# A change to a kernel

A Trainium2 kernel in raw Bass. Each change is traced through the code before it is run; then its result is given, and at the end why.

## The inputs

From the reference program:

~~~python
kernel_name = 'mk_seq_preln_d4_jaxref_r8_87b3b8'
~~~

The reference program's inputs, by name, type and shape:

~~~text
L0_attn_x: float32 [1, 2048, 128]
L0_attn_Wq: float32 [128, 128]
L0_attn_bq: float32 [128]
L0_attn_Wk: float32 [128, 128]
L0_attn_bk: float32 [128]
L0_attn_Wv: float32 [128, 128]
L0_attn_bv: float32 [128]
L0_attn_Wo: float32 [128, 128]
L0_attn_bo: float32 [128]
L0_ffn_W1: float32 [512, 128]
L0_ffn_W2: float32 [128, 512]
L0_ffn_ln_g: float32 [128]
L0_ffn_ln_b: float32 [128]
L0_ffn_router_W: float32 [64, 128]
L0_ffn_router_b: float32 [64]
L0_ffn_raw_U: float32 [64, 128]
L0_ffn_raw_V: float32 [64, 128]
L0_ffn_gamma: float32 [1, 1, 128]
L1_attn_Wq: float32 [128, 128]
L1_attn_bq: float32 [128]
L1_attn_Wk: float32 [128, 128]
L1_attn_bk: float32 [128]
L1_attn_Wv: float32 [128, 128]
L1_attn_bv: float32 [128]
L1_attn_Wo: float32 [128, 128]
L1_attn_bo: float32 [128]
L1_ffn_w1: float32 [128, 512]
L1_ffn_b1: float32 [512]
L1_ffn_w2: float32 [512, 128]
L1_ffn_b2: float32 [128]
L2_attn_Wq: float32 [128, 1024]
L2_attn_Wk: float32 [128, 256]
L2_attn_Wv: float32 [128, 256]
L2_attn_Wo: float32 [1024, 128]
L2_ffn_gate_w: float32 [128, 8]
L2_ffn_w1: float32 [8, 128, 512]
L2_ffn_b1: float32 [8, 512]
L2_ffn_w2: float32 [8, 512, 128]
L2_ffn_b2: float32 [8, 128]
L2_ffn_gamma: float32 [128]
L2_ffn_beta: float32 [128]
L3_attn_w_att_val: float32 [16, 8, 8]
L3_attn_wv_w: float32 [128, 128]
L3_attn_wv_b: float32 [128]
L3_attn_out_w: float32 [128, 128]
L3_attn_out_b: float32 [128]
L3_ffn_norm_scale: float32 [128]
L3_ffn_gate_w: float32 [128, 8]
L3_ffn_gate_b: float32 [8]
L3_ffn_mlp1_w: float32 [8, 128, 512]
L3_ffn_mlp1_b: float32 [8, 512]
L3_ffn_mlp2_w: float32 [8, 256, 128]
L3_ffn_mlp2_b: float32 [8, 128]
~~~

## The kernel

This version passes the check below. Parts that the changes do not touch are left out, as marked.

~~~python
from contextlib import ExitStack
import numpy as np
import concourse.bass as bass
from concourse import mybir
ALU = mybir.AluOpType
ACT = mybir.ActivationFunctionType
AX = mybir.AxisListType
F32 = mybir.dt.float32
BF16 = mybir.dt.bfloat16
F16 = mybir.dt.float16
P = 128
S = 2048
H = 16
CW = 512
CH = S // CW
# ... lines 16 to 22 left out
def stage_semaphores(nc, ctx, name):
# ... lines 24 to 27 left out
    def sem(n):
        taken.append(nc.alloc_semaphore(f"{name}_{n}"))
        return taken[-1]
    ctx.callback(clear)
    return sem
def after(eng, sem, value):
    if not (isinstance(value, int) and value <= 0):
        eng.wait_ge(sem, value)
class Shape:
    def __init__(self, wide, scale, ident, group, blocks, dtype, v_cols, v_dims, order, max_row0, max_scale,
                 max_banks, out_bank0, out_banks, o_rows, q_loads, k_loads):
        self.wide = wide
        self.scale = scale
# ... lines 41 to 56 left out
def attention_core(nc, psum, cfg, q_ring, k_res, xn, w_v, v_width, v_all, load_k, load_q, store_o, name):
    with ExitStack() as ctx:
        def sb(n, shape, dt):
            return ctx.enter_context(nc.sbuf_tensor(f"{name}_{n}", shape, dt))
        sem = stage_semaphores(nc, ctx, name)
# ... lines 62 to 115 left out
        def _(pe):
            def max_tile(hm, qt, c, early=False):
# ... lines 118 to 120 left out
                after(pe, max_taken, n - (CH if early else reuse(c)) + 1)
# ... lines 122 to 128 left out
            def turn_max(hm):
                pe.wait_ge(head_max, hm + 1)
                if cfg.wide:
                    after(pe, sum_copied, hm - 1)
                nc.tensor.transpose(psum[0:TT, TURN_BANK, 0:P], neg_max[:, :],
                                    cfg.ident[:, :]).then_inc(max_turned, 1)
            def score_tile(h, kt, c):
# ... lines 136 to 138 left out
                after(pe, exp_done, n - CH + 1)
# ... lines 140 to 146 left out
            def pv(h, kt, first):
                if kt == 0 and first == 0:
                    pe.wait_ge(v_head_ready, h + 1)
                    after(pe, out_copied, h)
# ... lines 151 to 191 left out
            for qt in range(TT):
                for c in range(CH):
                    max_tile(0, qt, c, early=True)
                after(pe, v_copied, qt - 1)
# ... lines 196 to 220 left out
        def _(act):
# ... lines 222 to 224 left out
            def head(h):
                for kt in range(TT):
                    for c in range(CH):
                        act.wait_ge(scores_ready, h * (TT * CH) + (CH * kt + c + 1))
                        if c == 0 and not (isinstance(h, int) and h == 0 and kt < 2):
# ... lines 230 to 234 left out
                        nc.scalar.activation(probs[:, CH * (kt % 2) + c, :], psum[:, c, :], ACT.Exp,
                                             scale=cfg.scale).then_inc(exp_done, 1)
# ... lines 237 to 239 left out
        def add_up(eng, engine, h, kt, c, added):
            if kt == 0:
                return
            if kt == 1 and c % 2 == 0:
                after(eng, sum_ready, h)
            eng.wait_ge(exp_done, h * (TT * CH) + (CH * kt + c + 1))
            after(eng, added, h * (2 * (TT - 1)) + 2 * (kt - 2) + c % 2 + 1)
            before = probs[:, c, :] if kt == 1 else sums[:, c, :]
            engine.tensor_tensor(sums[:, c, :], before, probs[:, CH * (kt % 2) + c, :], ALU.add).then_inc(added, 1)
        @block.vector
        def _(dve):
            def take_max(hm, qt, c, early=False):
                n = hm * (TT * CH) + (CH * qt + c)
                dve.wait_ge(max_ready, n + 1)
                if qt == 0 and c == 0:
                    after(dve, head_max, hm)
                nc.vector.reduce_max(tile_max[:, CH * qt + c:CH * qt + c + 1],
                                     psum[:, max_bank(c, early), :], AX.X).then_inc(max_taken, 1)
                if qt == TT - 1 and c == CH - 1:
                    dve.wait_ge(max_taken, n + 1)
                    after(dve, max_turned, hm)
# ... lines 261 to 263 left out
            def copy_row(hm):
                dve.wait_ge(max_turned, hm + 1)
                after(dve, split_step, hm * 5)
                nc.vector.tensor_copy(max_row[:, :], psum[0:TT, TURN_BANK, 0:P]).then_inc(max_copied, 1)
            def copy_out(h):
                dve.wait_ge(pv_done, (h + 1) * TT)
                after(dve, out_stored, h * (16 * CH))
                nc.vector.tensor_copy(out_sb[:, :, :], psum[:, cfg.out_bank0:cfg.out_bank0 + cfg.out_banks, :]
                                      ).then_inc(out_copied, 1)
            def copy_sum(h):
                dve.wait_ge(sum_ready, h + 1)
                after(dve, sum_stored, h * 16)
# ... lines 276 to 315 left out
        def _(pool):
# ... lines 317 to 324 left out
            def fill_v(h):
                after(pool, pv_done, h * TT)
# ... lines 327 to 329 left out
            def split_max(hm):
                k = hm * 5
                pool.wait_ge(max_copied, hm + 1)
                after(pool, max_rows_in, hm * 48)
                nc.gpsimd.tensor_tensor(max_parts[:, 0, :], max_row[:, :], scale_row[:, :],
                                        ALU.mult).then_inc(split_step, 1)
                nc.gpsimd.tensor_tensor(max_rest[:, :], max_row[:, :], scale_row[:, :],
                                        ALU.mult).then_inc(split_step, 1)
# ... lines 338 to 365 left out
        def _(sp):
            def put_max_rows(hm):
                sp.wait_ge(split_step, (hm + 1) * 5)
                for j in range(3):
                    dst = q_ring[cfg.max_row0 + j:cfg.max_row0 + j + 1,
                                 bass.ds((hm % 4) * (cfg.blocks * S) + (cfg.blocks - 1) * S, S)]
                    sp.dma_start(dst, max_parts[:, j, :]).then_inc(max_rows_in, 16)
            def q_in(h):
                after(sp, exp_done, (h - 3) * (TT * CH))
                after(sp, q_loaded, h * (16 * cfg.q_loads))
# ... lines 376 to 406 left out
def attend(nc, psum, ident, xn, w_v, v_width, v_all, q_ring, k_res, q_dram, k_dram, o_dram, wide, scale, name):
    if wide:
        order = [("max", 0), ("score", 0), ("score", 1), ("max", 1), ("score", 2), ("score", 3), ("max", 2),
                 ("pv", 0), ("max", 3), ("pv", 2)]
        cfg = Shape(wide=True, scale=scale, ident=ident, group=4, blocks=2, dtype=F16, v_cols=64, v_dims=64,
# ... lines 412 to 429 left out
    else:
        order = [("max", 0), ("score", 0), ("score", 1), ("max", 1), ("score", 2), ("score", 3), ("max", 2),
                 ("max", 3), ("pv", 0)]
        cfg = Shape(wide=False, scale=scale, ident=ident, group=1, blocks=1, dtype=BF16, v_cols=32, v_dims=8,
# ... lines 434 to 450 left out
def normalise(nc, psum, name, src, dst, mean_w, pick, eps, centre=True, gain=None, shift=None):
    with ExitStack() as ctx:
        def sb(n, shape, dt=F32):
            return ctx.enter_context(nc.sbuf_tensor(f"{name}_{n}", shape, dt))
        sem = stage_semaphores(nc, ctx, name)
# ... lines 456 to 458 left out
        scale = sb("scale", [P, CW])
# ... lines 460 to 482 left out
        def _(pe):
# ... lines 484 to 492 left out
            for c in range(CH):
                if centre:
                    pe.wait_ge(centred_ready, c + 1)
                nc.tensor.matmul(psum[:, c, :], pick[:, c * P:(c + 1) * P], scale[:, :], start=True,
                                 stop=True).then_inc(picked, 1)
        @block.scalar
        def _(act):
# ... lines 500 to 505 left out
            nc.scalar.activation(spread[:, :], psum[:, VAR_BANK, :], ACT.Sqrt,
                                 bias=eps_col[:, :]).then_inc(spread_ready, 1)
        @block.vector
        def _(dve):
# ... lines 510 to 516 left out
            nc.vector.reciprocal(scale[:, :], spread[:, :]).then_inc(scale_ready, 1)
# ... lines 518 to 521 left out
            for c in range(CH):
                dve.wait_ge(picked, c + 1)
                if gain is None:
                    nc.vector.tensor_tensor(part(dst, c), part(centred, c), psum[:, c, :],
                                            ALU.mult).then_inc(unit_ready, 1)
                else:
                    nc.vector.scalar_tensor_tensor(part(dst, c), part(centred, c), affine[:, 0:1], psum[:, c, :],
                                                   ALU.mult, ALU.mult).then_inc(unit_ready, 1)
            if shift is not None:
                for c in range(CH):
                    dve.wait_ge(unit_ready, c + 1)
                    nc.vector.tensor_scalar(part(dst, c), part(dst, c), affine[:, 1:2], None, ALU.add)
def preset(eng, engine, q_ring, k_res, wide, n, done):
    half = k_res.shape[1] // 2
    q_half = q_ring.shape[1] // 2
    engine.memset(q_ring[:, n * q_half:(n + 1) * q_half].bitcast(F32), 0.0).then_inc(done, 1)
    eng.wait_ge(done, 1)
    if wide:
        for i, at in enumerate(range(n * half + S, (n + 1) * half, 2 * S)):
            engine.memset(k_res[64:P, at:at + S], MAX_UNIT).then_inc(done, 1)
            eng.wait_ge(done, i + 2)
    else:
        engine.memset(k_res[:, n * half:(n + 1) * half].bitcast(F32), ONE_PAIR).then_inc(done, 1)
def project(nc, psum, name, xn, jobs, w_loads, rope, w_v, w_v_dram, rings=None, mean_w=None, exp_scale=None,
# ... lines 546 to 551 left out
    with ExitStack() as ctx:
        def sb(n, shape, dt=F32):
            return ctx.enter_context(nc.sbuf_tensor(f"{name}_{n}", shape, dt))
        sem = stage_semaphores(nc, ctx, name)
# ... lines 556 to 597 left out
        def slot(c, n):
            return (c * J + n) % R if isinstance(c, int) else n % R
        def turns(c, n):
            return (c * J + n) // R if isinstance(c, int) else c * (J // R) + n // R
        def over_values(eng, steps):
            def chunk(c):
                for n in range(J):
                    for do, lag in steps:
                        if not isinstance(c, int) or c * J + n >= lag:
# ... lines 607 to 626 left out
        def _(sp):
            for dst, src in loads:
                sp.dma_start(dst, src).then_inc(w_in, 16)
# ... lines 630 to 642 left out
        def _(pe):
# ... lines 644 to 652 left out
            def matmul(c, n):
                after(pe, turned_done if rope is not None else value_ready, count(c, n - 1))
                x_c = xn[:, bass.ds(c * CW, CW)]
                mm = nc.tensor.matmul(psum[:, n % 2, :], w[:, n, :], x_c, start=True, stop=True)
                if rope is not None:
                    mm = nc.tensor.matmul(psum[:, 2 + n % 2, :], w_turned[:, n, :], x_c, start=True, stop=True)
                mm.then_inc(proj_ready, 1)
            over_values(pe, [(matmul, 0)])
        @block.scalar
        def _(act):
            act.wait_ge(w_in, 16 * len(loads))
            if not narrow:
                nc.scalar.activation(squares[:, :, :], w[:, :, :], ACT.Square).then_inc(squares_ready, 1)
                act.wait_ge(step, 2)
                nc.scalar.activation(bound[:, :], bound[:, :], ACT.Sqrt, scale=2.0 * P * P).then_inc(root_ready, 1)
            def biased(c, n):
                act.wait_ge(proj_ready, count(c, n + 1))
                after(act, low_ready, count(c, n - R + 1))
                nc.scalar.activation(value[:, slot(c, n), :], psum[:, n % 2, :], ACT.Identity,
                                     bias=b[:, n:n + 1]).then_inc(value_ready, 1)
            def high(c, n):
                act.wait_ge(value_ready, count(c, n + 1))
                after(act, stored[slot(c, n)], turns(c, n) * 16)
# ... lines 676 to 681 left out
        def _(dve):
            if rings is not None:
                preset(dve, nc.vector, *rings, not narrow, 0, dve_set)
            if not narrow:
                done = [0]
                def link(ins):
                    done[0] += 1
                    ins.then_inc(step, 1)
                    dve.wait_ge(step, done[0])
# ... lines 691 to 693 left out
                done[0] = 2
# ... lines 695 to 699 left out
                link(nc.vector.tensor_scalar(factor[:, :], unit[:, :], QK_BOUND, None, ALU.mult))
                link(nc.vector.tensor_tensor(both[:, :], factor[:, 0:1], factor[:, 1:2], ALU.mult))
                link(nc.vector.reciprocal(exp_scale[:, :], both[:, :]))
                link(nc.vector.tensor_scalar(exp_scale[:, :], exp_scale[:, :], 0.125, None, ALU.mult))
                for t in (w, w_turned):
                    for k, at in ((0, slice(0, q_jobs)), (1, slice(q_jobs, J))):
                        nc.vector.tensor_scalar(t[:, at, :], t[:, at, :], factor[:, k:k + 1], None,
                                                ALU.mult).then_inc(weights_ready, 1)
# ... lines 708 to 710 left out
            def turn(c, n):
                dve.wait_ge(proj_ready, count(c, n + 1))
                after(dve, value_ready, count(c, n - R + 1))
                at = bass.ds(c * CW, CW)
                for dst, bank, bias, table in ((by_cos, n % 2, b, cos), (by_sin, 2 + n % 2, b_turned, sin)):
                    if narrow:
                        ins = nc.vector.scalar_tensor_tensor(dst[:, slot(c, n), :], psum[:, bank, :],
                                                             bias[:, n:n + 1], table[:, at], ALU.add, ALU.mult)
                    else:
                        ins = nc.vector.tensor_tensor(dst[:, slot(c, n), :], psum[:, bank, :], table[:, at], ALU.mult)
# ... lines 721 to 733 left out
        def _(pool):
            if rings is not None:
                preset(pool, nc.gpsimd, *rings, not narrow, 1, pool_set)
            def add(c, n):
                pool.wait_ge(turned_done, count(c, n + 1))
                after(pool, low_ready, count(c, n - R + 1))
                nc.gpsimd.tensor_tensor(value[:, slot(c, n), :], by_cos[:, slot(c, n), :], by_sin[:, slot(c, n), :],
                                        ALU.add).then_inc(value_ready, 1)
# ... lines 742 to 745 left out
            steps = [(add, 0)] if rope is not None else []
            if narrow:
                steps.append((subtract, 1))
            over_values(pool, steps)
def project_out(nc, psum, name, o_dram, d, w_dram, b_dram, b_v_dram, spread_dram, x):
# ... lines 751 to 753 left out
    with ExitStack() as ctx:
        def sb(n, shape, dt=F32):
            return ctx.enter_context(nc.sbuf_tensor(f"{name}_{n}", shape, dt))
        sem = stage_semaphores(nc, ctx, name)
# ... lines 758 to 776 left out
        y_part = sem("y_part")
# ... lines 778 to 802 left out
        def _(pe):
# ... lines 804 to 810 left out
            def spread_sums(n):
                c, g = units[n]
                after(pe, o_ready, n - 1)
                nc.tensor.matmul(psum[:, n % 2, :], spread[:, g * P:(g + 1) * P],
                                 inverse_row[:, c * CW:(c + 1) * CW], start=True, stop=True).then_inc(spread_ready, 1)
            def out(n):
                c, g = units[n]
                pe.wait_ge(o_ready, n + 1)
                nc.tensor.matmul(psum[:, CH + c, :], w[:, g, :], o_unit[:, n % 2, :],
                                 start=g == 0, stop=g == groups - 1).then_inc(y_part, 1)
# ... lines 821 to 826 left out
        def _(dve):
# ... lines 828 to 831 left out
            else:
                dve.wait_ge(bias_ready, 1)
                dve.wait_ge(consts_in, 16 * n_loads)
                nc.vector.tensor_tensor(b_all[:, :], psum[:, 3, 0:1], b[:, :], ALU.add).then_inc(b_ready, 1)
            n = 0
            for c in range(CH):
                for g in range(groups):
                    dve.wait_ge(o_in[g], 16)
                    dve.wait_ge(spread_ready, n + 1)
                    after(dve, y_part, n - 1)
                    nc.vector.tensor_tensor(o_unit[:, n % 2, :], o[:, g, c * CW:(c + 1) * CW], psum[:, n % 2, :],
                                            ALU.mult).then_inc(o_ready, 1)
                    n += 1
            dve.wait_ge(b_ready, 1)
            for c in range(CH):
                dve.wait_ge(y_part, groups * (c + 1))
                at = slice(c * CW, (c + 1) * CW)
                nc.vector.scalar_tensor_tensor(x[:, at], psum[:, CH + c, :], b_all[:, 0:1], x[:, at],
                                               ALU.add, ALU.add).then_inc(x_ready, 1)
def mlp(nc, psum, name, xn, w1_dram, b1_dram, w2_dram, b2_dram, x):
    HB = 4
    with ExitStack() as ctx:
        def sb(n, shape, dt=F32):
            return ctx.enter_context(nc.sbuf_tensor(f"{name}_{n}", shape, dt))
        sem = stage_semaphores(nc, ctx, name)
        w1 = sb("w1", [P, HB * P])
        w2 = sb("w2", [P, HB, P])
        b1 = sb("b1", [P, HB])
        b2 = sb("b2", [P, 1])
        hidden = sb("hidden", [P, HB, CW])
        w_in = sem("w_in")
        b_clear = sem("b_clear")
        h_ready = sem("h_ready")
        h_done = sem("h_done")
        y_ready = sem("y_ready")
        y_part = sem("y_part")
        x_ready = sem("x_ready")
        loads = [(w1[:, :], w1_dram), (w2[:, :, :], w2_dram)]
        if b1_dram is not None:
            loads += [(b1[:, :], b1_dram), (b2[:, :], b2_dram)]
        block = ctx.enter_context(nc.Block())
        @block.sync
        def _(sp):
            for dst, src in loads:
                sp.dma_start(dst, src).then_inc(w_in, 16)
        @block.tensor
        def _(pe):
            pe.wait_ge(w_in, 16 * len(loads))
            units = [(c, j) for c in range(CH) for j in range(HB)]
            def out(n):
                c, j = units[n]
                pe.wait_ge(h_done, n + 1)
                nc.tensor.matmul(psum[:, CH + c, :], w2[:, j, :], hidden[:, j, :], start=j == 0,
                                 stop=j == HB - 1).then_inc(y_part, 1)
            for n, (c, j) in enumerate(units):
                after(pe, h_done, n - 1)
                nc.tensor.matmul(psum[:, n % 2, :], w1[:, j * P:(j + 1) * P], xn[:, c * CW:(c + 1) * CW],
                                 start=True, stop=True).then_inc(h_ready, 1)
# ... lines 890 to 893 left out
        def _(act):
# ... lines 895 to 898 left out
            for c in range(CH):
                for j in range(HB):
                    act.wait_ge(h_ready, n + 1)
                    after(act, y_part, n - HB + 1)
                    nc.scalar.activation(hidden[:, j, :], psum[:, n % 2, :], ACT.Gelu,
                                         bias=b1[:, j:j + 1]).then_inc(h_done, 1)
                    n += 1
        @block.vector
        def _(dve):
            dve.wait_ge(w_in, 16 * len(loads))
            if b1_dram is None:
                nc.vector.memset(b2[:, :], 0.0).then_inc(y_ready, 1)
                nc.vector.memset(b1[:, :], 0.0).then_inc(b_clear, 1)
                dve.wait_ge(y_ready, 1)
            for c in range(CH):
                dve.wait_ge(y_part, HB * (c + 1))
                at = slice(c * CW, (c + 1) * CW)
                nc.vector.scalar_tensor_tensor(x[:, at], psum[:, CH + c, :], b2[:, 0:1], x[:, at],
                                               ALU.add, ALU.add).then_inc(x_ready, 1)
def route(nc, psum, name, t, w_dram, b_dram, E, gates_t, ident, kind):
    with ExitStack() as ctx:
        def sb(n, shape, dt=F32):
            return ctx.enter_context(nc.sbuf_tensor(f"{name}_{n}", shape, dt))
        sem = stage_semaphores(nc, ctx, name)
# ... lines 923 to 958 left out
        def _(pe):
            pe.wait_ge(w_in, 16 * n_loads)
            for i in range(TT):
                after(pe, logit_taken, i - 3)
# ... lines 963 to 969 left out
        def _(dve):
# ... lines 971 to 976 left out
            for i in range(TT):
# ... lines 978 to 980 left out
                else:
                    ins = nc.vector.tensor_tensor(logits[:, i, :], psum[:, i % 4, 0:E], b[:, :], ALU.add)
# ... lines 983 to 985 left out
            if kind == "latent":
                link(nc.vector.tensor_scalar(t1[:, :, :], logits[:, :, :], 10.0, -10.0, ALU.min, ALU.max))
                link(nc.vector.tensor_scalar(t2[:, :, :], t1[:, :, :], -1.0, None, ALU.mult))
                nc.vector.tensor_tensor(t3[:, :, :], t1[:, :, :], t2[:, :, :], ALU.min).then_inc(act_in, 1)
                dve.wait_ge(act_out, 1)
                link(nc.vector.tensor_scalar(t3[:, :, :], t2[:, :, :], 1.0, None, ALU.add))
                nc.vector.tensor_scalar(logits[:, :, :], t3[:, :, :], -1.0, None, ALU.add).then_inc(act_in, 1)
                dve.wait_ge(act_in, 2)
                link(nc.vector.reciprocal(gates[:, :, :], logits[:, :, :]))
                link(nc.vector.tensor_tensor(logits[:, :, :], t2[:, :, :], gates[:, :, :], ALU.mult))
                dve.wait_ge(act_out, 2)
                link(nc.vector.tensor_tensor(t2[:, :, :], logits[:, :, :], t3[:, :, :], ALU.mult))
                link(nc.vector.tensor_scalar(t3[:, :, :], t1[:, :, :], 0.0, None, ALU.max))
                link(nc.vector.tensor_tensor(t1[:, :, :], t3[:, :, :], t2[:, :, :], ALU.add))
# ... lines 1000 to 1006 left out
                link(nc.vector.tensor_tensor(t2[:, :, :], t1[:, :, :], t3[:, :, :], ALU.mult))
                nc.vector.tensor_reduce(col[:, :], top[:, :, :], AX.X, ALU.add).then_inc(act_in, 1)
                dve.wait_ge(act_in, 3)
                link(nc.vector.tensor_scalar(col2[:, :], col[:, :], 1e-6, None, ALU.add))
                link(nc.vector.reciprocal(col3[:, :], col2[:, :]))
                dve.wait_ge(act_out, 3)
                link(nc.vector.tensor_tensor(col2[:, :], col3[:, :], index_f[:, :, 0], ALU.mult))
                nc.vector.tensor_tensor(gates[:, :, :], t2[:, :, :],
                                        col2[:, :].unsqueeze(2).broadcast_to(full), ALU.mult).then_inc(gates_ready, 1)
            else:
# ... lines 1017 to 1021 left out
                if kind == "probs":
                    link(nc.vector.tensor_reduce(col2[:, :], t2[:, :, :], AX.X, ALU.add))
                    link(nc.vector.reciprocal(col3[:, :], col2[:, :]))
                    link(nc.vector.tensor_tensor(t3[:, :, :], t2[:, :, :],
                                                 col3[:, :].unsqueeze(2).broadcast_to(full), ALU.mult))
# ... lines 1027 to 1040 left out
                link(nc.vector.tensor_tensor(logits[:, :, :], t1[:, :, :], t3[:, :, :], ALU.add))
                link(nc.vector.tensor_tensor(t1[:, :, :], logits[:, :, :], t2[:, :, :], ALU.mult))
                link(nc.vector.tensor_reduce(col2[:, :], t1[:, :, :], AX.X, ALU.add))
                link(nc.vector.reciprocal(col3[:, :], col2[:, :]))
                nc.vector.tensor_tensor(gates[:, :, :], t1[:, :, :],
                                        col3[:, :].unsqueeze(2).broadcast_to(full), ALU.mult).then_inc(gates_ready, 1)
# ... lines 1047 to 1051 left out
        def _(act):
            act.wait_ge(act_in, 1)
            if kind == "latent":
# ... lines 1055 to 1057 left out
                act.wait_ge(act_in, 3)
                nc.scalar.activation(index_f[:, :, 0], col[:, :], ACT.Tanh).then_inc(act_out, 1)
            else:
                nc.scalar.activation(t2[:, :, :], t1[:, :, :], ACT.Exp).then_inc(act_out, 1)
def latent(nc, psum, name, xn, u_t_dram, u_dram, v_dram, gamma_dram, gates_t, x):
    E = 64
    with ExitStack() as ctx:
        def sb(n, shape, dt=F32):
            return ctx.enter_context(nc.sbuf_tensor(f"{name}_{n}", shape, dt))
        sem = stage_semaphores(nc, ctx, name)
        u_t = sb("u_t", [P, E])
        uv = sb("uv", [E, 2, P])
        squares = sb("squares", [E, 2, P])
        length = sb("length", [E, 2])
        root = sb("root", [E, 2])
        inverse = sb("inverse", [E, 2])
        both = sb("both", [E, 1])
        gamma = sb("gamma", [P, 1])
        mixed = sb("mixed", [E, CH, CW])
        w_in = sem("w_in")
        step = sem("step")
        length_ready = sem("length_ready")
        root_ready = sem("root_ready")
        h_ready = sem("h_ready")
        mixed_ready = sem("mixed_ready")
        y_ready = sem("y_ready")
        x_ready = sem("x_ready")
        block = ctx.enter_context(nc.Block())
        @block.sync
        def _(sp):
            for dst, src in ((u_t[:, :], u_t_dram), (uv[:, 0, :], u_dram), (uv[:, 1, :], v_dram),
                             (gamma[:, :], gamma_dram)):
                sp.dma_start(dst, src).then_inc(w_in, 16)
        @block.tensor
        def _(pe):
            pe.wait_ge(w_in, 64)
            for c in range(CH):
                nc.tensor.matmul(psum[0:E, c, :], u_t[:, :], xn[:, c * CW:(c + 1) * CW], start=True,
                                 stop=True).then_inc(h_ready, 1)
            for c in range(CH):
                pe.wait_ge(mixed_ready, c + 1)
                nc.tensor.matmul(psum[:, CH + c, :], uv[:, 1, :], mixed[:, c, :], start=True,
                                 stop=True).then_inc(y_ready, 1)
        @block.scalar
        def _(act):
            act.wait_ge(length_ready, 1)
            nc.scalar.activation(root[:, :], length[:, :], ACT.Sqrt).then_inc(root_ready, 1)
        @block.vector
        def _(dve):
            count = [0]
            def link(ins):
                count[0] += 1
                ins.then_inc(step, 1)
                dve.wait_ge(step, count[0])
            dve.wait_ge(w_in, 64)
            link(nc.vector.tensor_tensor(squares[:, :, :], uv[:, :, :], uv[:, :, :], ALU.mult))
            nc.vector.tensor_reduce(length[:, :], squares[:, :, :], AX.X, ALU.add).then_inc(length_ready, 1)
            dve.wait_ge(root_ready, 1)
            link(nc.vector.tensor_scalar(length[:, :], root[:, :], 1e-6, None, ALU.max))
            link(nc.vector.reciprocal(inverse[:, :], length[:, :]))
            link(nc.vector.tensor_tensor(both[:, :], inverse[:, 0:1], inverse[:, 1:2], ALU.mult))
            for c in range(CH):
                dve.wait_ge(h_ready, c + 1)
                nc.vector.scalar_tensor_tensor(mixed[:, c, :], psum[0:E, c, :], both[:, 0:1],
                                               gates_t[0:E, c * CW:(c + 1) * CW], ALU.mult,
                                               ALU.mult).then_inc(mixed_ready, 1)
            for c in range(CH):
                dve.wait_ge(y_ready, c + 1)
                at = slice(c * CW, (c + 1) * CW)
                nc.vector.scalar_tensor_tensor(x[:, at], psum[:, CH + c, :], gamma[:, 0:1], x[:, at],
                                               ALU.mult, ALU.add).then_inc(x_ready, 1)
def experts(nc, psum, name, t, residual, gates_t, gates_dram, w1_dram, b1_dram, w2_dram, b2_dram, x, kind):
    E, HB = 8, 4
    OB = 4 if kind == "gelu" else 2
    with ExitStack() as ctx:
        def sb(n, shape, dt=F32):
            return ctx.enter_context(nc.sbuf_tensor(f"{name}_{n}", shape, dt))
        sem = stage_semaphores(nc, ctx, name)
        w1 = sb("w1", [P, E, HB * P])
        w2 = sb("w2", [P, E, OB, P])
# ... lines 1138 to 1157 stand in the diff
        bias_ready = sem("bias_ready")
        total_step = sem("total_step")
        extra_ready = sem("extra_ready")
        x_ready = sem("x_ready")
        glu_ready = sem("glu_ready")
        sig_ready = sem("sig_ready")
        lin_ready = sem("lin_ready")
        prod_ready = sem("prod_ready")
        block = ctx.enter_context(nc.Block())
        order = [0, 1, 2, 3] if kind == "gelu" else [0, 2, 1, 3]
        NY = E * OB
        NH = E * HB
        def over_chunks(eng, body):
            body(0)
            with eng.Fori(1, CH) as c:
                body(c)
        @block.sync
        def _(sp):
            sp.dma_start(gates_dram[:, :], gates_t[0:E, :]).then_inc(gates_out, 16)
            sp.dma_start(b1[:, :], b1_dram).then_inc(b_in, 16)
            sp.dma_start(b2[:, :], b2_dram).then_inc(b_in, 16)
            for e in range(E):
                sp.dma_start(w1[:, e, :], w1_dram[:, e, :]).then_inc(w_in[e], 16)
                sp.dma_start(w2[:, e, :, :], w2_dram[:, e, :, :]).then_inc(w_in[e], 16)
            sp.wait_ge(gates_out, 16)
            def chunk(c):
                after(sp, y_taken, c * E)
                sp.dma_start(gate[:, :, :], gates_dram[:, bass.ds(c * CW, CW)].partition_broadcast(P)
                             ).then_inc(gate_in, 16)
            over_chunks(sp, chunk)
        @block.tensor
        def _(pe):
            def out(c, e, j):
# ... lines 1191 to 1198 stand in the diff
                nc.tensor.matmul(psum[:, 6, :], b2[:, :], gates_t[0:E, bass.ds(c * CW, CW)], start=True,
                                 stop=True).then_inc(bias_ready, 1)
                waiting = []
                for e in range(E):
                    pe.wait_ge(w_in[e], 32)
                    for i, j in enumerate(order):
                        k = e * HB + i
# ... lines 1206 to 1212 stand in the diff
                            waiting.append((e, j))
                            if len(waiting) > 2:
                                out(c, *waiting.pop(0))
# ... lines 1216 to 1222 stand in the diff
            over_chunks(pe, chunk)
# ... lines 1224 to 1229 stand in the diff
                        for j in range(HB):
                            n = c * NH + (e * HB + j)
                            act.wait_ge(h_ready, n + 1)
                            after(act, y_part, n - HB + 1)
                            nc.scalar.activation(hidden[:, j, :], psum[:, j, :], ACT.Gelu,
# ... lines 1235 to 1246 stand in the diff
            def take(c, e):
                dve.wait_ge(y_part, c * NY + (e * OB + OB))
                after(dve, total_step, c * E + (e - 1))
                nc.vector.tensor_tensor(gated[:, e % 2, :], psum[:, 4 + e % 2, :], gate[:, e, :],
                                        ALU.mult).then_inc(y_taken, 1)
            def chunk(c):
                at = bass.ds(c * CW, CW)
                dve.wait_ge(bias_ready, c + 1)
                after(dve, total_step, c * E)
                nc.vector.tensor_tensor(extra[:, :], psum[:, 6, :], residual[:, at],
                                        ALU.add).then_inc(extra_ready, 1)
                dve.wait_ge(gate_in, (c + 1) * 16)
# ... lines 1259 to 1284 stand in the diff
            over_chunks(dve, chunk)
        @block.gpsimd
        def _(pool):
            def add_up(c, e):
                pool.wait_ge(y_taken, c * E + (e + 1))
                if e == 0:
                    pool.wait_ge(extra_ready, c + 1)
                    after(pool, x_ready, c)
                    nc.gpsimd.tensor_tensor(total[:, :], extra[:, :], gated[:, 0, :],
                                            ALU.add).then_inc(total_step, 1)
                else:
                    pool.wait_ge(total_step, c * E + e)
                    nc.gpsimd.tensor_tensor(total[:, :], total[:, :], gated[:, e % 2, :],
                                            ALU.add).then_inc(total_step, 1)
            def chunk(c):
# ... lines 1300 to 1310 stand in the diff
                add_up(c, E - 1)
                at = bass.ds(c * CW, CW)
                pool.wait_ge(total_step, (c + 1) * E)
                nc.gpsimd.tensor_tensor(x[:, at], x[:, at], total[:, :], ALU.add).then_inc(x_ready, 1)
            over_chunks(pool, chunk)
def block_stack(nc, a, out):
    with ExitStack() as ctx:
        psum = ctx.enter_context(nc.psum_tensor("psum", [P, 8, CW], F32))
        x = ctx.enter_context(nc.sbuf_tensor("x", [P, S], F32))
        xn = ctx.enter_context(nc.sbuf_tensor("xn", [P, S], F32))
        ident = ctx.enter_context(nc.sbuf_tensor("ident", [P, P], F32))
        mean_w = ctx.enter_context(nc.sbuf_tensor("mean_w", [P, P], F32))
        pick = ctx.enter_context(nc.sbuf_tensor("pick", [P, CH * P], F32))
        loaded = ctx.enter_context(nc.semaphore("loaded"))
        dve_set = ctx.enter_context(nc.semaphore("dve_set"))
        pool_set = ctx.enter_context(nc.semaphore("pool_set"))
        def dram(name, shape, dt=F32):
            return nc.dram_tensor(name, shape, dt).ap()
        def narrow_attention(n, jobs, w_loads, rope, q_ring, k_res, q_dram, k_dram, rings=None):
            o_dram = dram(f"o{n}", (H, 9, S))
            with nc.sbuf_tensor(f"v_all{n}", [P, TT, P], F32) as v_all, \
                    nc.sbuf_tensor(f"w_v{n}", [P, P], F32) as w_v:
                project(nc, psum, f"proj{n}", xn, jobs, w_loads, rope, w_v[:, :], a[f"l{n}_wv"], rings)
                attend(nc, psum, ident, xn, w_v, P, v_all, q_ring, k_res, q_dram, k_dram, o_dram, False,
                       8 ** -0.5, f"att{n}")
            project_out(nc, psum, f"out{n}", o_dram, 8, a[f"l{n}_wo"], a[f"l{n}_bo"], a[f"l{n}_bv"],
                        a["spread_narrow"], x)
        with nc.sbuf_tensor("q_ring", [P, 4 * S], BF16) as q_ring, nc.sbuf_tensor("k_res", [P, H * S], BF16) as k_res:
            with nc.Block() as block:
                @block.sync
                def _(sp):
                    for c in range(CH):
                        at = slice(c * CW, (c + 1) * CW)
                        sp.dma_start(x[:, at], a["x_t"][:, at]).then_inc(loaded, 16)
                    sp.dma_start(ident[:, :], a["identity"]).then_inc(loaded, 16)
                    sp.dma_start(pick[:, :], a["pick"]).then_inc(loaded, 16)
                    sp.wait_ge(loaded, 16 * (CH + 2))
                @block.vector
                def _(dve):
                    nc.vector.memset(mean_w[:, :], 1.0 / P)
                    preset(dve, nc.vector, q_ring, k_res, False, 0, dve_set)
                @block.gpsimd
                def _(pool):
                    preset(pool, nc.gpsimd, q_ring, k_res, False, 1, pool_set)
            normalise(nc, psum, "norm0a", x, xn, mean_w, pick, 1e-5)
            q, k = dram("q0", (3, P, S), BF16), dram("k0", (3, P, S), BF16)
            narrow_attention(0, [(a["l0_bq"], None, q), (a["l0_bk"], None, k)],
                             [(0, 1, a["l0_wq"], None), (1, 1, a["l0_wk"], None)], None, q_ring, k_res, q, k)
            normalise(nc, psum, "norm0f", x, xn, mean_w, pick, 1e-5)
            with nc.sbuf_tensor("gates0", [64, S], F32) as gates_t:
                with nc.sbuf_tensor("router_in0", [P, S], F32) as router_in:
                    normalise(nc, psum, "norm0r", xn, router_in, mean_w, pick, 1e-5, gain=a["l0_ln_g"],
                              shift=a["l0_ln_b"])
                    route(nc, psum, "route0", router_in, a["l0_router"], a["l0_router_b"], 64, gates_t, ident,
                          "latent")
                latent(nc, psum, "latent0", xn, a["l0_u_t"], a["l0_u"], a["l0_v"], a["l0_gamma"], gates_t, x)
            mlp(nc, psum, "mlp0", xn, a["l0_w1"], None, a["l0_w2"], None, x)
            normalise(nc, psum, "norm1a", x, xn, mean_w, pick, 1e-5)
            q, k = dram("q1", (3, P, S), BF16), dram("k1", (3, P, S), BF16)
            narrow_attention(1, [(a["l1_bq"], a["l1_bq_turned"], q), (a["l1_bk"], a["l1_bk_turned"], k)],
                             [(0, 1, a["l1_wq"], a["l1_wq_turned"]), (1, 1, a["l1_wk"], a["l1_wk_turned"])],
                             (a["l1_cos"], a["l1_sin"]), q_ring, k_res, q, k)
            normalise(nc, psum, "norm1f", x, xn, mean_w, pick, 1e-5)
            mlp(nc, psum, "mlp1", xn, a["l1_w1"], a["l1_b1"], a["l1_w2"], a["l1_b2"], x)
        normalise(nc, psum, "norm2a", x, xn, mean_w, pick, 1e-5)
        q, k, o = dram("q2", (2, 8 * P, S), F16), dram("k2", (2, 2 * P, S), F16), dram("o2", (H, 65, S))
        jobs = [(None, None, q[:, i * P:(i + 1) * P, :]) for i in range(8)]
        jobs += [(None, None, k[:, i * P:(i + 1) * P, :]) for i in range(2)]
        w_loads = [(0, 8, a["l2_wq"], a["l2_wq_turned"]), (8, 2, a["l2_wk"], a["l2_wk_turned"])]
        with nc.sbuf_tensor("v_all2", [P, TT, 2 * P], F32) as v_all, \
                nc.sbuf_tensor("w_v2", [P, 2 * P], F32) as w_v, nc.sbuf_tensor("exp_scale", [P, 1], F32) as exp_scale, \
                nc.sbuf_tensor("q_ring2", [P, 4 * 2 * S], F16) as q_ring, \
                nc.sbuf_tensor("k_res2", [P, 4 * 2 * S], F16) as k_res:
            project(nc, psum, "proj2", xn, jobs, w_loads, (a["l2_cos"], a["l2_sin"]), w_v[:, :], a["l2_wv"],
                    (q_ring, k_res), mean_w, exp_scale, 8)
            attend(nc, psum, ident, xn, w_v, 2 * P, v_all, q_ring, k_res, q, k, o, True, exp_scale[:, :], "att2")
        project_out(nc, psum, "out2", o, 64, a["l2_wo"], None, None, a["spread_wide"], x)
        normalise(nc, psum, "norm2f", x, xn, mean_w, pick, 1e-5)
        with nc.sbuf_tensor("gates2", [8, S], F32) as gates_t, nc.sbuf_tensor("expert_in2", [P, S], F32) as t:
            normalise(nc, psum, "norm2e", xn, t, mean_w, pick, 1e-5, gain=a["l2_gamma"], shift=a["l2_beta"])
            route(nc, psum, "route2", t, a["l2_gate"], None, 8, gates_t, ident, "probs")
            experts(nc, psum, "moe2", t, xn, gates_t, dram("gates2_dram", (8, S)), a["l2_w1"], a["l2_b1"], a["l2_w2"],
                    a["l2_b2"], x, "gelu")
        with nc.sbuf_tensor("q_ring3", [P, 4 * S], BF16) as q_ring, nc.sbuf_tensor("k_res3", [P, H * S], BF16) as k_res:
# ... lines 1395 to 1400 left out
        with nc.sbuf_tensor("gates3", [8, S], F32) as gates_t, nc.sbuf_tensor("expert_in3", [P, S], F32) as t:
            normalise(nc, psum, "norm3e", xn, t, mean_w, pick, 1e-5, centre=False, gain=a["l3_norm"])
            route(nc, psum, "route3", t, a["l3_gate"], a["l3_gate_b"], 8, gates_t, ident, "logits")
            experts(nc, psum, "moe3", t, xn, gates_t, dram("gates3_dram", (8, S)), a["l3_w1"], a["l3_b1"], a["l3_w2"],
                    a["l3_b2"], x, "swiglu")
# ... lines 1406 to 1472 left out
def kernel(**inputs):
# ... lines 1474 to 1477 left out
    for name, value in layout({k: np.asarray(v) for k, v in inputs.items()}).items():
        value = np.ascontiguousarray(value)
        arrays[f"in_{name}"] = value
        args[name] = nc.dram_tensor(f"in_{name}", value.shape, mybir.dt.from_np(value.dtype),
                                    kind="ExternalInput").ap()
    out = nc.dram_tensor("out_y_t", (P, S), F32, kind="ExternalOutput").ap()
# ... lines 1484 to 1486 left out
~~~

## The check

Each version is built for the chip and then run in the instruction-level simulator with its race detector on. The run must end, and the outputs must be finite and agree with the reference within bounds. A version can fail by a data race, a semaphore race, a deadlock, NaN or inf, wrong values, a read of memory that it has not written, or a refusal by the build. The simulator fills memory that was never written with NaN and refuses most reads of bytes that still belong to an earlier tile.

## Change 1, to the kernel above

~~~diff
--- before.py
+++ after.py
@@ -1138,20 +1138,20 @@
         b1 = sb("b1", [P, E * HB])
         b2 = sb("b2", [E, P])
         gate = sb("gate", [P, E, CW])
-        hidden = sb("hidden", [P, OB, CW])
+        hidden = sb("hidden", [P, 4, CW])
         gated = sb("gated", [P, 2, CW])
         total = sb("total", [P, CW])
         extra = sb("extra", [P, CW])
-        glu = sb("glu", [P, 2, CW])
-        sig = sb("sig", [P, 2, CW])
-        lin = sb("lin", [P, 2, CW])
-        prod = sb("prod", [P, 2, CW])
+        glu = sb("glu", [P, 4, CW])
+        sig = sb("sig", [P, 4, CW])
+        lin = sb("lin", [P, 4, CW])
+        prod = sb("prod", [P, 4, CW])
         w_in = [sem(f"w_in{e}") for e in range(E)]
         b_in = sem("b_in")
         gates_out = sem("gates_out")
         gate_in = sem("gate_in")
         h_ready = sem("h_ready")
-        h_taken = sem("h_taken")
+        raw_ready = sem("raw_ready")
         h_done = sem("h_done")
         y_part = sem("y_part")
         y_taken = sem("y_taken")
@@ -1191,8 +1191,8 @@
                 pe.wait_ge(h_done, c * NY + (e * OB + j + 1))
                 if j == 0:
                     after(pe, y_taken, c * E + (e - 1))
-                nc.tensor.matmul(psum[:, 4 + e % 2, :], w2[:, e, j, :], hidden[:, j, :], start=j == 0,
-                                 stop=j == OB - 1).then_inc(y_part, 1)
+                nc.tensor.matmul(psum[:, 4 + e % 2, :], w2[:, e, j, :], hidden[:, (e * OB + j) % 4, :],
+                                 start=j == 0, stop=j == OB - 1).then_inc(y_part, 1)
             def chunk(c):
                 pe.wait_ge(b_in, 32)
                 after(pe, extra_ready, c)
@@ -1206,7 +1206,7 @@
                         if kind == "gelu":
                             after(pe, h_done, c * NH + (k - 3))
                         else:
-                            after(pe, h_taken, c * (NH // 2) + (k // 2 - 1))
+                            after(pe, raw_ready, c * NH + 2 * (k // 2 - 1))
                         nc.tensor.matmul(psum[:, k % 4, :], w1[:, e, j * P:(j + 1) * P],
                                          t[:, bass.ds(c * CW, CW)], start=True, stop=True).then_inc(h_ready, 1)
                         if kind == "gelu":
@@ -1216,7 +1216,7 @@
                         else:
                             if j >= 2:
                                 waiting.append((e, j - 2))
-                                if len(waiting) > 2:
+                                if len(waiting) > 3:
                                     out(c, *waiting.pop(0))
                 for e, j in waiting:
                     out(c, e, j)
@@ -1224,6 +1224,11 @@
         @block.scalar
         def _(act):
             act.wait_ge(b_in, 32)
+            def gate_half(c, k):
+                act.wait_ge(glu_ready, c * NY + (k + 1))
+                after(act, h_done, c * NY + (k - 3))
+                nc.scalar.activation(sig[:, k % 4, :], glu[:, k % 4, :], ACT.Sigmoid,
+                                     scale=1.702).then_inc(sig_ready, 1)
             def chunk(c):
                 for e in range(E):
                     if kind == "gelu":
@@ -1235,12 +1240,19 @@
                                                  bias=b1[:, e * HB + j:e * HB + j + 1]).then_inc(h_done, 1)
                     else:
                         for j in range(2):
-                            n = c * NY + (e * 2 + j)
-                            act.wait_ge(glu_ready, n + 1)
-                            after(act, prod_ready, n - 1)
-                            nc.scalar.activation(sig[:, j, :], glu[:, j, :], ACT.Sigmoid,
-                                                 scale=1.702).then_inc(sig_ready, 1)
+                            k = e * 2 + j
+                            n = c * NY + k
+                            after(act, prod_ready, c * NY + (k - 3))
+                            for i, dst in ((0, glu), (1, lin)):
+                                b = e * HB + 2 * i + j
+                                act.wait_ge(h_ready, c * NH + (2 * k + i + 1))
+                                nc.scalar.activation(dst[:, k % 4, :], psum[:, (2 * k + i) % 4, :], ACT.Identity,
+                                                     bias=b1[:, b:b + 1]).then_inc(raw_ready, 1)
+                            if k or not isinstance(c, int):
+                                gate_half(c, k - 1)
             over_chunks(act, chunk)
+            if kind == "swiglu":
+                gate_half(CH, -1)
         @block.vector
         def _(dve):
             dve.wait_ge(b_in, 32)
@@ -1259,26 +1271,19 @@
                 for e in range(E):
                     if kind == "swiglu":
                         for j in range(2):
-                            n = c * NY + (e * 2 + j)
-                            m = c * NH + (e * HB + 2 * j)
-                            bank = (e * HB + 2 * j) % 4
-                            dve.wait_ge(h_ready, m + 1)
-                            after(dve, prod_ready, n - 1)
-                            nc.vector.tensor_scalar(glu[:, j, :], psum[:, bank, :],
-                                                    b1[:, e * HB + j:e * HB + j + 1], 7.0, ALU.add,
+                            k = e * 2 + j
+                            dve.wait_ge(raw_ready, c * NH + (2 * k + 1))
+                            nc.vector.tensor_scalar(glu[:, k % 4, :], glu[:, k % 4, :], 7.0, None,
                                                     ALU.min).then_inc(glu_ready, 1)
-                            dve.wait_ge(h_ready, m + 2)
-                            dve.wait_ge(glu_ready, n + 1)
-                            after(dve, h_done, n - 1)
-                            nc.vector.tensor_scalar(lin[:, j, :], psum[:, bank + 1, :],
-                                                    b1[:, e * HB + 2 + j:e * HB + 3 + j], 7.0, ALU.add,
-                                                    ALU.min).then_inc(h_taken, 1)
-                            dve.wait_ge(h_taken, n + 1)
-                            nc.vector.tensor_scalar(lin[:, j, :], lin[:, j, :], -7.0, 1.0, ALU.max,
-                                                    ALU.add).then_inc(lin_ready, 1)
-                            dve.wait_ge(sig_ready, n + 1)
-                            nc.vector.tensor_tensor(prod[:, j, :], glu[:, j, :], sig[:, j, :],
-                                                    ALU.mult).then_inc(prod_ready, 1)
+                            dve.wait_ge(raw_ready, c * NH + (2 * k + 2))
+                            nc.vector.tensor_scalar(lin[:, k % 4, :], lin[:, k % 4, :], 7.0, -7.0, ALU.min,
+                                                    ALU.max).then_inc(lin_ready, 1)
+                            dve.wait_ge(glu_ready, c * NY + (k + 1))
+                            dve.wait_ge(lin_ready, c * NY + (k + 1))
+                            after(dve, h_done, c * NY + (k - 3))
+                            nc.vector.scalar_tensor_tensor(prod[:, k % 4, :], lin[:, k % 4, :], 1.0,
+                                                           glu[:, k % 4, :], ALU.add, ALU.mult
+                                                           ).then_inc(prod_ready, 1)
                     if e:
                         take(c, e - 1)
                 take(c, E - 1)
@@ -1300,11 +1305,11 @@
                 for e in range(E):
                     if kind == "swiglu":
                         for j in range(2):
-                            n = c * NY + (e * 2 + j)
-                            pool.wait_ge(prod_ready, n + 1)
-                            pool.wait_ge(lin_ready, n + 1)
-                            after(pool, y_part, n - 1)
-                            nc.gpsimd.tensor_tensor(hidden[:, j, :], prod[:, j, :], lin[:, j, :],
+                            k = e * 2 + j
+                            pool.wait_ge(prod_ready, c * NY + (k + 1))
+                            pool.wait_ge(sig_ready, c * NY + (k + 1))
+                            after(pool, y_part, c * NY + (k - 3))
+                            nc.gpsimd.tensor_tensor(hidden[:, k % 4, :], prod[:, k % 4, :], sig[:, k % 4, :],
                                                     ALU.mult).then_inc(h_done, 1)
                     if e:
                         add_up(c, e - 1)
~~~

### Trace

1. Diff in order.
- Buffers: `hidden` becomes [P,4,CW]. `glu`, `sig`, `lin` and `prod` go from 2 to 4 slots.
- Semaphores: `h_taken` is replaced by `raw_ready`.
- PE `out`: reads `hidden[:, (e*OB+j)%4, :]`.
- PE `chunk`: swiglu bank reuse now waits on `raw_ready`, and the queue of pending outs grows from 2 to 3.
- ACT: new `gate_half`. ACT copies PSUM banks 0-3 with bias into `glu` and `lin`, then computes the sigmoid one unit late. A final `gate_half(CH, -1)` follows the loop.
- DVE: clamps in place, then computes `prod = (lin+1)*glu`.
- Pool: `hidden = prod*sig`, slots modulo 4.

2. Space. In the gelu call, w1 is 16384 bytes per partition, w2 16384, gate 16384, hidden 8192, gated 4096, total and extra 4096 together, the four new-size buffers 32768, and the biases under 1 KiB. That is about 97 KiB. x, xn, ident, mean_w, pick, gates and t add about 35 KiB. This is far below the roughly 208 KiB usable, and the semaphore count is unchanged.

3. Gelu path. OB = 4, so `(e*4+j)%4` = j, the slot that ACT writes. `hidden` had 4 slots before. Its queue limit of 2 is in its own branch. Nothing changes for layer 2.

4. Swiglu constants: OB = 2, NY = 16, NH = 32, order [0,2,1,3]. Unit u = 2e+j uses matmuls 2u (glu) and 2u+1 (lin). ACT's bias column `e*HB + 2*i + j` gives j for i=0 and 2+j for i=1. For e=3, j=1 (u=7), the columns are 13 and 15 and the matmuls are 14 and 15, in banks 2 and 3. PE's i=2 and i=3 take order entries 1 and 3, so they agree.

5. Is a PSUM bank overwritten while ACT reads it? Matmul k reuses the bank of k-4, so it needs `raw_ready` ≥ k-3. The wait is `c*NH + 2*(k//2-1)`: k=8 gives 6 (needs 5), k=9 gives 6 (needs 6), k=31 gives 28 (needs 28). The ordering holds, and it is by bank. ACT reading PSUM into SBUF is legal, and Pool touches only SBUF.

6. Slot reuse in `glu` and `lin`. ACT at unit k waits `prod_ready` ≥ c*NY+k-3, so the product of unit k-4 has read both. The sigmoid of k-4 also reads `glu`, and it is on ACT itself. Is its completion established? Unit k's matmuls are issued after `out` of unit k-4 (the queue pops when it reaches 4, after unit k-1). That out waits `h_done` ≥ k-3, Pool waited `sig_ready` for that unit, and ACT waits `h_ready` of unit k. The chain runs through PE, so the slot is free.

7. The remaining slots. `prod` waits `h_done` ≥ k-3 on DVE. `sig` waits `h_done` ≥ k-3 inside `gate_half`. `hidden` waits `y_part` ≥ k-3, and each out adds one to it. Each names the release of unit k-4, four slots back. The in-place clamps wait on `raw_ready` for 2k+1 and 2k+2, and the product waits `glu_ready` and `lin_ready`, so read-after-write on DVE is covered by semaphores.

8. Values: lin is clamped to [-7,7], then +1, times clamped glu, times sigmoid(1.702·glu). Before, `max` and `+1` came after the min, with the same arithmetic up to order. That closes on algebra.

9. Progress within chunk 0. ACT step k=0 does raw for unit 0 and no sigmoid, since c is the int 0. Step k=1 does raw of unit 1, then sigmoid 0. PE issues matmuls of units 0 and 1 freely. Unit 2 needs raw_ready 2 and unit 3 needs 4. Then out(unit 0) waits `h_done` 1, which needs sigmoid 0, issued at step 1. At unit 8, out(4) comes before it, needs sigmoid 4, which is issued at ACT step 5, and the matmuls of unit 5 are already out. DVE's `take(c, e-1)` at e=4 waits for outs 6 and 7. Out 7 follows matmuls of unit 10, which need raw up to unit 8, which ACT can reach with products 0 to 4 done. No cycle in the middle.

10. The end of chunk 0. PE issues unit 15's matmuls (k=30, 31), pops out(12), and then runs `for e, j in waiting: out(c, e, j)` for units 13, 14 and 15. The last is out(0,7,1), which waits `h_done` ≥ 0*16 + 7*2+1+1 = 16. Pool's 16th increment waits `sig_ready` ≥ 16. Which ACT instruction raises `sig_ready` to 16?

11. ACT in chunk 0, step k=15: raw of unit 15, then `gate_half(0, 14)`, which makes sig_ready 15. The chunk body ends there. The sigmoid of unit 15 is `gate_half(c, k - 1)` at k=0 of the `Fori` body with c=1. Before it stand the raw copies of that step: `act.wait_ge(h_ready, c * NH + (2 * k + i + 1))` = `h_ready` ≥ 33. The trailing `gate_half(CH, -1)` serves only the last chunk.

12. Who raises `h_ready` to 33? It takes PE's first matmul of chunk 1. In PE's stream it stands after the flush of chunk 0, that is after the wait for `h_done` ≥ 16. So PE waits for Pool, Pool for ACT's sixteenth sigmoid, and ACT for PE's matmul 33. Could an earlier wait let ACT through? ACT's first wait at that step, `prod_ready` ≥ 16-3 = 13, is met, but `h_ready` stays at 32. Each queue meets its waits in program order, and no other instruction increments these semaphores.

13. The cycle holds on every schedule. DVE is also left waiting for `y_part` 16 in `take(0, 7)`. The layer 3 call passes "swiglu", so this path runs. The slot and bank checks gave no earlier race, and the kernel reaches this point with valid data. The forecast is a hang at the first chunk boundary of the swiglu experts: the delayed sigmoid crosses the boundary while PE drains its outs before it.

Verdict before the run: it deadlocks (chance of passing: 3 in 100).

### Result

The version deadlocked.

~~~text
DeadlockException: Deadlock detected!
simulate(): machine quiescent with 10 timeline(s) still parked — deadlock:
  Core 0: PE waits for PL, PL waits for ACT, ACT waits for PE.
  The program has branches, so an instruction said to be still to come may never run.
  Core 0: PE is stuck at I-20695 (Matmult, kernel.py:1194): moe3_h_done (Sem116) is 15 and must be >= 16. PL I-21798 (TensorTensor, kernel.py:1312) would add 1, but comes 1 instruction after I-21797, where PL is stuck; 16 more instructions would add to it.
  Core 0: PL is stuck at I-21797 (EventSemaphore, just before kernel.py:1312): moe3_sig_ready (Sem124) is 15 and must be >= 16. ACT I-21052 (Activation, kernel.py:1230) would add 1, but comes 4 instructions after I-21043, where ACT is stuck; 16 more instructions would add to it.
  Core 0: ACT is stuck at I-21043 (Activation, kernel.py:1249): moe3_h_ready (Sem114) is 32 and must be >= 33. PE I-20718 (Matmult, kernel.py:1210) would add 1, but comes 9 instructions after I-20695, where PE is stuck; 31 more instructions would add to it.
  Core 0: SP is stuck at I-22376 (FusedRegOps, just before kernel.py:1185): moe3_y_taken (Sem118) is 7 and must be >= 8. DVE I-21423 (TensorTensor, kernel.py:1262) would add 1, but comes 1 instruction after I-21422, where DVE is stuck; 8 more instructions would add to it.
  Core 0: DVE is stuck at I-21422 (EventSemaphore, just before kernel.py:1262): moe3_y_part (Sem117) is 15 and must be >= 16. P
~~~

## Trying a fix

Steps 10 to 12 found it: PE holds at `moe3_h_done` 15 of 16, Pool at `moe3_sig_ready` 15 of 16, ACT at `moe3_h_ready` 32 of 33. `gate_half(c, k - 1)` must not cross chunks; ACT must issue each chunk's sixteenth sigmoid before its `Fori` edge.

~~~diff
--- before.py
+++ after.py
@@ -1249,9 +1249,9 @@
                                 nc.scalar.activation(dst[:, k % 4, :], psum[:, (2 * k + i) % 4, :], ACT.Identity,
                                                      bias=b1[:, b:b + 1]).then_inc(raw_ready, 1)
-                            if k or not isinstance(c, int):
+                            if k:
                                 gate_half(c, k - 1)
+                if kind == "swiglu":
+                    gate_half(c, NY - 1)
             over_chunks(act, chunk)
-            if kind == "swiglu":
-                gate_half(CH, -1)
         @block.vector
         def _(dve):
~~~

Each chunk now ends with `gate_half(c, 15)`, which needs only `glu_ready` 16 and `h_done` 13 of that chunk; both precede PE's last out. `sig_ready` still rises 16 times per chunk, so later counts hold, and no buffer grows. Slot reuse across chunks stays ordered through PE's flush, and the one-unit delay remains inside a chunk. The risk is a race or wrong value in later chunks that the hang hid. Chance of passing: 90 in 100.

The patched version passed the check.

The run confirms that closing each chunk with its own sixteenth sigmoid cures the hang, and that no race or wrong value stood behind it in the simulator; the patched version was not run on a chip. The patch gives up the one-unit delay only across the chunk edge; inside a chunk it stays. PE still drains its waiting outs at every boundary, and that drain was another place to mend. The try misstates one count: at k = 15, `c * NY + (k - 3)` asks for `h_done` 12 of the chunk, not 13. That is the release of unit 11, and it also precedes PE's last out.

## Why change 1 failed

The deciding rule comes from the code: each engine meets its waits in its own order, and in this call only Pool adds to `h_done`, only ACT to `sig_ready` and only PE to `h_ready`. Before the change, ACT issued each sigmoid in its own unit's step, so none was left over. A chip would hang too; the Trainium skill's page on debugging hangs lists unsatisfiable semaphore waits as a cause.

The trace in hindsight. The forecast of a deadlock was right, and steps 10 to 12 decided it. Step 13's DVE wait is confirmed as well. Step 9's middle trip holds: unit 10 needs `raw_ready` 18, so raw copies through unit 8, which need products 0 to 4. The result settles the question of step 12, whether an earlier wait stops ACT: it is stuck on `h_ready`, not on `prod_ready`. One wording of step 12 is loose: PE's first matmul of chunk 1 is the bias matmul, which adds to `bias_ready`; the one that raises `h_ready` to 33 is the first with `w1`, and both stand after the flush. The failing run tested the slot and bank closings of steps 5 to 7 only up to the hang; the patched version ran past every chunk boundary with those lines unchanged, and the race detector found nothing.

To carry over. When a change delays one engine's stage by a unit across a loop boundary, check at the end of the first body whether another engine drains that unit before issuing what the delayed stage's engine must wait for ahead of that stage.
